# A change to a kernel

A Trainium2 kernel in raw Bass. Each change is traced through the code before it is run; then its result is given, and at the end why.

## The inputs

The reference program's inputs, by name, type and shape:

~~~text
x: float32 [8, 1024, 128]
adj: int32 [8, 1024, 1024]
L0_gnn_W: float32 [256, 128]
L0_gnn_b: float32 [128]
L1_gnn_Wqkv: float32 [384, 128]
L1_gnn_bqkv: float32 [384]
L1_gnn_Wo: float32 [128, 128]
L1_gnn_bo: float32 [128]
L1_gnn_ln1_g: float32 [128]
L1_gnn_ln1_b: float32 [128]
L1_gnn_W1: float32 [512, 128]
L1_gnn_b1: float32 [512]
L1_gnn_W2: float32 [128, 512]
L1_gnn_b2: float32 [128]
L1_gnn_ln2_g: float32 [128]
L1_gnn_ln2_b: float32 [128]
~~~

## The kernel

This version passes the check below. Parts that the changes do not touch are left out, as marked.

~~~python
import concourse.bass as bass
from concourse import mybir
from contextlib import ExitStack
fp32 = mybir.dt.float32
bf16 = mybir.dt.bfloat16
fp16 = mybir.dt.float16
i32 = mybir.dt.int32
fp8 = mybir.dt.float8e5
ALU = mybir.AluOpType
ACT = mybir.ActivationFunctionType
AX = mybir.AxisListType
B, N, C = 8, 1024, 128
P = 128
T = N // P
HALF = N // 2
TH = T // 2
S = 25
LW = 32
DEST, COUNT = 25, 26
HEADS, D = 8, 16
DFF = 4 * C
FC = DFF // P
EPS = 1e-5
SCALE = 1.0 / D ** 0.5
MASKED = -float(2 ** 100)
GROUP = 4
SPAN = P // GROUP
VW = D + 1
UNITS = 4
STEPS = UNITS * T
SAFE = 60.0 / SCALE
CHUNKS = 8
CW = N // CHUNKS
MAGIC = float(0x5F3759DF)
NA = 13
BASE = [16, 11, 10, 9, 8, 7, 6, 5]
CUTS = [[18, 20, S], [12, S], [11, S], [10, S], [9, S], [8, S], [7, S], [6, S]]
PACE = [(15, 3, 0, 21), (21, 3, 1, 24), (25, 3, 0, 28), (28, 3, 2, 31), (32, 3, 0, 34), (35, 3, 1, 37), (38, 3, 0, 39), (43, 3, 2, 45)]
# ... lines 39 to 41 left out
EARLY_FIRSTS = 28
SCATTER_PACE = {2: 20, 3: 47}
SCATTER_LATE = 40
FIRST = 5
AHEAD = 2
SORT_BANK = (2, 1)
L0B, BO = range(2)
G2, B2R, BOR = range(3)
PROJECTIONS = [(0, 0), (1, 0), (1, 1), (0, 1)]
FAR_AT = {0: [(0, 0), (1, 1)], 1: [(2, 0)], 2: [(3, 1), (4, 0)], 4: [(5, 1)], 5: [(6, 2)], 6: [(7, 2)]}
FAR_AT_0 = {0: [(0, 0), (1, 1)], 1: [(2, 0)], 2: [(3, 1), (4, 0)], 4: [(5, 1)], 5: [(6, 0)], 6: [(7, 1)]}
NEAR_0 = [(0, 2), (1, 0), (2, 1), (3, 2), (4, 0), (5, 1), (6, 2), (7, 0)]
NEAR_AT = {17: [(0, 2)], 23: [(1, 2), (2, 0)], 24: [(3, 2), (4, 0)], 25: [(5, 2)], 31: [(6, 1), (7, 2)]}
NEAR_AT_1 = {17: [(0, 2), (1, 0)], 20: [(2, 2)], 21: [(3, 2)], 23: [(4, 2)], 24: [(5, 2)], 25: [(6, 2)], 31: [(7, 2)]}
H_AT = {17: (0, 2), 19: (2, 4), 21: (4, 5), 22: (5, 8)}
H_AT_1 = {22: (0, 4), 23: (4, 8)}
CTXT_AT, EARLY_CTXT_AT = [{3}, {3}], {20}
OUTPROJ_AT, EARLY_OUTPROJ_AT = [{4}, {5}], {21}
NT_AT, EARLY_NT_AT = [{8}, {8}], {25}
HID_AT = [{9: [(0, 0), (1, 1)], 10: [(2, 0), (3, 1)]}, {13: [(0, 1), (1, 2)], 14: [(2, 1), (3, 2)]}]
EARLY_HID_AT = {26: [(0, 1), (1, 2)], 27: [(2, 1), (3, 2)]}
FFN_AT = [{11: 0, 12: 1}, {15: 0, 16: 1}]
EARLY_FFN_AT = {28: 0, 29: 1}
SUM_AT, EARLY_SUM_AT = [{14}, {17}], {31}
PROJ_AT = {26: [(0, 0)], 27: [(1, 1)], 28: [(2, 2)], 29: [(3, 0)]}
PROJ_AT_1 = {28: [(0, 0), (1, 1)], 29: [(2, 2), (3, 0)]}
PROJ_BANK = dict(pair for pairs in PROJ_AT.values() for pair in pairs)
VALUE_BANK = (1, 2)
MASK_AT = {4: [(2, 2)], 7: [(2, 3)], 11: [(2, 4)], 12: [(2, 5)], 15: [(2, 6)], 16: [(2, 7)], 18: [(3, 0)], 21: [(3, 1)]}
MASK_AT_1 = {1: [(2, 0)], 2: [(2, 1)], 4: [(2, 2)], 6: [(2, 3)], 7: [(2, 4)], 11: [(2, 5)], 12: [(2, 6)], 15: [(2, 7)], 18: [(3, 0)], 21: [(3, 1)]}
MASK_AT_0 = {0: [(1, 6)], 1: [(1, 7)], 12: [(2, 0)], 13: [(2, 1)], 15: [(2, 2)], 17: [(2, 3)], 19: [(2, 4)], 20: [(2, 5)], 24: [(2, 6)], 25: [(2, 7)]}
MASK_AT_FRONT = {-2: {0: [(2, t) for t in range(T)]}, -1: {10: [(2, 0), (2, 1), (2, 2), (2, 3)], 24: [(2, 4), (2, 5)]}}
GRAPHS = 3
AGGS = 4
RANK_AT = {0: (-2, 3, 7, 8), 1: (0, 0, 2, 4), 2: (0, 19, 21, None), 3: (1, 11, 12, None)}
def rank_bank(r):
    return 1 if r == 2 else 2
def aggregate_steps(f):
    return {0: (5, 21, 25), 1: (22, 23, 27)}.get(f, (20, 21, 25))
def projections_at(f):
    return PROJ_AT_1 if f == 1 else PROJ_AT
def masks_at(s):
    return MASK_AT_FRONT.get(s, {}) if s < 0 else (MASK_AT_0, MASK_AT_1, MASK_AT)[min(s, 2)]
def near_at(f):
    return ({}, NEAR_AT_1)[f] if f < 2 else NEAR_AT
def rank_steps(r):
    return RANK_AT.get(r, (r - 2, 3, 7, None))
def base_of(f, t):
    return max(BASE[t], FIRST + 1) if f < AHEAD else BASE[t]
def cuts_of(f, t):
    return [c for c in CUTS[t] if c > base_of(f, t)]
def least(f):
    return FIRST if f < AHEAD else 0
def layer_done(p, h):
    return 4 * p + 2 * h + 1
def sum_turned(p, h):
    return 4 * p + 2 * h + 2
def layer_taken(p, h):
    return (2 * p + h) * (TH + 1) + 1
def sum_taken(p, h):
    return (2 * p + h + 1) * (TH + 1)
def tile_landings(f, t):
    return sum(base_of(e, t) for e in range(f + 1))
def firsts(f):
    return (T + 2) * min(f, AHEAD)
def lows(f):
    return firsts(AHEAD) + f - AHEAD + 1
class Chain:
    def __init__(self, eng, sem):
        self.eng, self.sem, self.n = eng, sem, 0
    def step(self, ins):
        ins.then_inc(self.sem, 1)
        self.n += 1
    def settle(self):
        self.eng.wait_ge(self.sem, self.n)
    def link(self, ins):
        self.step(ins)
        self.settle()
def program(nc, x, adj, L0_W, L0_b, Wqkv, bqkv, Wo, bo, ln1_g, ln1_b, W1, b1, W2, b2, ln2_g, ln2_b, out):
    h_rows = nc.dram_tensor("h_rows", [B * (N + 1), C], fp32).ap()
    lists = [nc.dram_tensor("neighbour_lists%d" % k, [N, LW], i32).ap() for k in range(2)]
    pooled = [nc.dram_tensor("pooled_rows%d" % k, [N, C], fp32).ap() for k in range(2)]
    ctx = ExitStack()
    with ctx:
        def sb(name, shape, dt=fp32):
            return ctx.enter_context(nc.sbuf_tensor(name, shape, dt))
        def sem(name):
            return ctx.enter_context(nc.semaphore(name))
# ... lines 130 to 132 left out
        before = sb("before", [P, P], bf16)
        onesb = sb("onesb", [P, P], bf16)
# ... lines 135 to 163 left out
        onehot = sb("onehot", [P, T, COUNT], bf16)
        above = sb("above", [P, T, COUNT], bf16)
        abovesum = sb("abovesum", [P, COUNT], bf16)
# ... lines 167 to 221 left out
        sc = ctx.enter_context(nc.psum_tensor("sc", [P, 4, HALF], fp32))
        cb = ctx.enter_context(nc.psum_tensor("cb", [P, HALF], fp32))
        m = ctx.enter_context(nc.psum_tensor("m", [P, 3, HALF], fp32))
# ... lines 225 to 248 left out
        s_rank_counts = sem("rank_counts")
# ... lines 250 to 307 left out
        ADJ = [s_adj_in0, s_adj_in1]
        VA = [s_va_in0, s_va_in1]
        VA_LOADS = 16 * (2 * GROUP - 1)
        W_LOADS = 16 * (1 + 3 + 1 + FC + 1 + 2 + 2 + 2 * 2 * GROUP + FC + 3 + 1)
        def live(g):
            return 0 <= g < B
        def rows_of(t):
            return t.rearrange("(t p) c -> p t c", p=P)
        def graph(t, g):
            return rows_of(t[g, :, :])
        def table(g):
            return h_rows[g * (N + 1):g * (N + 1) + N, :]
        def keys_of(g, f, kt):
            cols = slice(kt * P, (kt + 1) * P)
            return k_g1[:, f % 2, cols] if g else k_g0[:, cols]
        def keys_in_half(g, f, h):
            cols = slice(h * HALF, (h + 1) * HALF)
            return k_g1[:, f % 2, cols] if g else k_g0[:, cols]
        def queries_of(g, f, qh):
            return q_far[:, f % 2, g, :] if qh else q_near[:, g, :]
        def projected(a, g, h, f):
            if a == 0:
                return queries_of(g, f, h)
            cols = slice(h * HALF, (h + 1) * HALF)
            return k_g1[:, f % 2, cols] if g else k_g0[:, cols]
        def first_row(h):
            return h % GROUP * SPAN + h // GROUP * D
        def closing(s, n, late, early):
            pairs = []
            for h in range(2):
                if live(s - 1) and not (s == B and h == 0) and n in late[h]:
                    pairs.append((s - 1, h, late[h]))
            if s == B - 1 and n in early:
                pairs.append((s, 0, early))
            return pairs
        def first_maxima(f):
            return h2[:, 1, :, :] if f else y
        def first_slots(t):
            return nba[:, t // 2 % 2, t % 2 * FIRST:(t % 2 + 1) * FIRST, :]
        def slots_of(t, i, lo, hi):
            spans = []
            if lo < NA:
                spans.append(nba[:, i % 2, lo:min(hi, NA), :])
            if hi > NA:
                spans.append(nbb[:, max(lo, NA) - NA:hi - NA, :])
            return spans
        with nc.Block() as block:
            @block.sync
            def _(sp):
                def load_list_tile(l, t):
                    i = l * T + t
                    if i >= 2:
                        sp.wait_ge(s_adj_used, i - 1)
                    sp.dma_start(adj_t[:, t % 2, :], adj[l, t * P:(t + 1) * P, :]).then_inc(ADJ[t % 2], 16)
                def load_shift(g, qh):
                    sp.wait_ge(s_nflag, g + 1)
                    wide = sp.value_load(nflag_i[0:1, g % 2:g % 2 + 1], min_val=0, max_val=1)
                    with sp.If(wide > 0):
                        sp.wait_ge(s_gshift, 4 * g + 2 * qh + 2)
                        for h in range(HEADS):
                            q = queries_of(h // GROUP, g, qh)
                            at = h % GROUP * SPAN + (D - first_row(h) % SPAN)
                            sp.dma_start(q[at:at + 1, :], shf[h * TH:(h + 1) * TH, :]).then_inc(s_shift_in, 16)
                    with sp.Else():
                        sp.sem_inc(s_shift_in, 16 * HEADS)
                def turn_values(f, hg):
                    sp.wait_ge(s_v_sb, 2 * f + 2)
                    if f:
                        sp.wait_ge(s_pv, STEPS * f - (0 if hg else T))
                    for a in range(GROUP):
                        at = a * SPAN
                        h = hg * GROUP + a
                        sp.dma_start(va[0:P - at, hg, a, :, :], v_rows[at:P, h, :, :]).then_inc(VA[hg], 16)
                        if a:
                            sp.dma_start(va[P - at:P, hg, a, :, :], v_rows[0:at, h, :, :]).then_inc(VA[hg], 16)
                def sent(f):
                    for k in range(AGGS):
                        sp.wait_ge(s_pooled_out[k], 16 * T // AGGS * (f - 1))
                def store_half(p, h):
                    sp.wait_ge(s_out_ready, 2 * p + h + 1)
                    k = slice(h * TH, (h + 1) * TH)
                    sp.dma_start(graph(out, p)[:, k, :], y2[:, k, :]).then_inc(s_out_stored, 16)
                def store_h_rows(l):
                    sp.wait_ge(s_h_ready, T * (l + 1))
                    if l == 0:
                        sp.wait_ge(s_h_rows_out, 16)
                    sp.dma_start(rows_of(table(l)), xh[:, :, :]).then_inc(s_h_rows_out, 16)
                def load_x1_half(f, h):
                    k = slice(h * TH, (h + 1) * TH)
                    sp.dma_start(x1[:, f % 2, k, :], graph(x, f)[:, k, :]).then_inc(s_x1_in, 16)
                def load_x(l):
                    if l:
                        sp.wait_ge(s_h_rows_out, 16 * (l + 1))
                    sp.dma_start(xh[:, :, :], graph(x, l)).then_inc(s_x_in, 16)
                def load_h(f):
                    if f:
                        sp.wait_ge(s_hT_ready, 2 * f)
                    else:
                        sp.wait_ge(s_h_rows_out, 32)
                    sp.dma_start(hl[:, :, :], rows_of(table(f))).then_inc(s_hl_in, 16)
                def load_pooled(f):
                    sent(f + 1)
                    sp.wait_ge(s_aT_ready, 2 * f)
                    sp.dma_start(ag[:, :, :], rows_of(pooled[f % 2])).then_inc(s_ag_in, 16)
# ... lines 412 to 493 left out
            def paced(f, t, k):
                pace = {1: PACE_1, 2: PACE_2, 3: PACE_3}.get(f, PACE)
                first, a_step, ahead, last = pace[t]
                return 2 * (STEPS * max(f - AHEAD, 0) + min(first + (k - least(f) + ahead) // a_step, last))
            def scatter_paced(r, t):
                if r in SCATTER_PACE:
                    return 2 * (SCATTER_PACE[r] + (t + 2) // 3)
                return 2 * (STEPS * (r - 1 - AHEAD) + SCATTER_LATE + (t + 1) // 3)
            def first_paced(t, k):
                return 2 * ((FIRST * t + k - EARLY_FIRSTS) // 3)
            @block.gpsimd
            def _(pool):
# ... lines 506 to 520 left out
                pool.iota(node_i[:, :], pattern=[[P, T]], base=0, channel_multiplier=1)
                pool.iota(level_i[:, :], pattern=[[1, COUNT]], base=0, channel_multiplier=0).then_inc(s_setup, 1)
                pool.wait_ge(s_setup, 2)
                pool.affine_select(out=head_sum[:, :, :], in_=head_sum[:, :, :], compare_op=ALU.is_ge, fill=0.0, base=D - 1,
# ... lines 525 to 529 left out
                def load_lists(r):
                    pool.wait_ge(s_lists_out, 16 * T * (r + 1 - AHEAD))
                    k = r % 2
                    pool.dma_start(lsorted[:, k, :, :], rows_of(lists[k])).then_inc(s_lists_in, 16)
                def scatter_lists(r):
                    pool.wait_ge(s_ranks, 2 * (r + 1))
                    k = r % 2
                    for t in range(T):
                        pool.wait_ge(s_scores, scatter_paced(r, t))
                        pool.indirect_dma_start(out=lists[k][:, :], out_offset=bass.IndirectOffsetOnAxis(ap=rank_i[:, t:t + 1], axis=0),
                                                in_=lst[:, t, :], in_offset=None).then_inc(s_lists_out, 16)
                def send(f, t):
                    pool.wait_ge(s_pooled, f * T + t + 1)
                    k = f % 2
                    pool.indirect_dma_start(out=pooled[k][:, :], out_offset=bass.IndirectOffsetOnAxis(ap=lsorted[:, k, t, DEST:DEST + 1], axis=0),
                                            in_=agg[:, t % AGGS, :], in_offset=None).then_inc(s_pooled_out[t % AGGS], 16)
                def gather_tile(f, t):
                    i = f * T + t
                    n = pool.value_load(lsorted[0:1, f % 2, t, COUNT:COUNT + 1], min_val=0, max_val=S)
                    def gather(lo, hi, landed):
                        if f < AHEAD and lo < NA and t < 2:
# ... lines 551 to 563 left out
                    def further(lo, cuts):
                        with pool.If(n > lo):
                            gather(lo, cuts[0], s_more[f][t])
                            if len(cuts) > 1:
                                further(cuts[0], cuts[1:])
                    gather(least(f), base_of(f, t), s_pool[t])
                    further(base_of(f, t), cuts_of(f, t))
                def gather_first(f, t):
                    pool.wait_ge(s_first_lists, TH * f + t // 2 + 1)
                    if t >= 4:
                        pool.wait_ge(s_first_pooled, firsts(f) + t - 3)
                    elif f:
                        pool.wait_ge(s_pooled, T * f - 1 + t // 2)
                    for k in range(FIRST):
                        if f and first_paced(t, k) > 0:
                            pool.wait_ge(s_scores, first_paced(t, k))
                        pool.indirect_dma_start(out=first_slots(t)[:, k, :], out_offset=None, in_=h_rows[0:(f + 1) * (N + 1), :],
                                                in_offset=bass.IndirectOffsetOnAxis(ap=first_lst[:, t, k:k + 1], axis=0)).then_inc(s_pool[t], 16)
                def beta2(p):
                    k = p % 2
                    pool.wait_ge(s_h2_ready, 2 * p + 2)
                    nc.gpsimd.tensor_tensor(x1[:, k, :, :], x1[:, k, :, :], rows[:, B2R:B2R + 1, :].to_broadcast([P, T, C]), ALU.add).then_inc(s_x1b, 1)
                for f in range(B):
                    pool.wait_ge(s_h_rows_out, 16 * (f + 2))
# ... lines 588 to 621 left out
            def _(dve):
                ch = Chain(dve, s_chain)
                def moments(src, st, mv, tiles=(0, T)):
                    for t in range(*tiles):
                        ch.step(nc.vector.bn_stats(st[:, t, :], src(t)))
                    ch.settle()
                    for t in range(*tiles):
                        ch.step(nc.vector.bn_aggr(mv[:, t, :], st[:, t, :]))
                    ch.settle()
                def inverse_roots(mv, w, tiles=(0, T)):
                    k = slice(*tiles)
                    mv, w = mv[:, k, :], w[:, :, k]
                    v = mv[:, :, 1]
# ... lines 635 to 647 left out
                def setup():
                    nc.vector.memset(lst[:, :, :], 0)
                    nc.vector.memset(cb[:, :], 0.0).then_inc(s_setup_dve, 1)
                    dve.wait_ge(s_setup, 2)
                    nc.vector.tensor_copy(prio[:, :], first_prio)
                    nc.vector.tensor_copy(ident8[:, :], identf[:, :], saturate=False)
                    nc.vector.tensor_copy(level[:, :], level_i[:, :]).then_inc(s_setup_dve, 1)
                    dve.wait_ge(s_setup_dve, 2)
                def bias_tiles():
# ... lines 657 to 659 left out
                    ch.link(nc.vector.tensor_reduce(packed[:, :], head_sum[:, :, :].rearrange("p h g -> p g h"), AX.X, ALU.add))
                    rows_in = packed[:, :].rearrange("p (a g) -> p a g", a=1).to_broadcast([P, 2, 2])
                    ch.link(nc.vector.tensor_tensor(bqk_abs[:, :, :], bqk[:, :, :], rows_in, ALU.mult))
                    ch.link(nc.vector.tensor_reduce(pmax[:, :], bqk_abs[:, :, :], AX.X, ALU.max, apply_absolute_value=True))
                    ch.link(nc.vector.tensor_copy(bqk_abs[:, :, 0], pmax[:, :]))
                    dve.wait_ge(s_weights_ready, 4)
# ... lines 666 to 673 left out
                def list_tile(l, t):
                    dve.wait_ge(ADJ[t % 2], 16 * (TH * l + t // 2 + 1))
                    if l:
                        dve.wait_ge(s_m1_ready, T * (l - 1) + t + 1)
                    nc.vector.scalar_tensor_tensor(out=keys[:, t, :], in0=adj_t[:, t % 2, :], scalar=0.0, in1=prio[:, :],
                                                   op0=ALU.not_equal, op1=ALU.mult).then_inc(s_adj_used, 1)
                    dve.wait_ge(s_adj_used, l * T + t + 1)
                    for c in range(CHUNKS):
                        ch.step(nc.vector.max(cand[:, t, 8 * c:8 * c + 8], keys[:, t, c * CW:(c + 1) * CW]))
# ... lines 683 to 698 left out
                def find_crowded():
                    ch.settle()
                    eighth = cand[:, :, :].rearrange("p t (c k) -> p t c k", k=8)[:, :, :, 7]
                    ch.link(nc.vector.tensor_reduce(full[:, 1:1 + T], eighth, AX.X, ALU.max))
                    nc.vector.tensor_reduce(full[:, 0:1], full[:, 1:1 + T], AX.X, ALU.max).then_inc(s_full_ready, 1)
# ... lines 704 to 724 left out
                def make_lists(r):
                    ch.link(nc.vector.tensor_scalar(rprod[:, :, 0:S], vals[:, :, 0:S], 0.0, None, ALU.is_gt))
                    ch.link(nc.vector.tensor_reduce(cnt[:, :], rprod[:, :, 0:S], AX.X, ALU.add))
                    levels = level[:, :].rearrange("p (a v) -> p a v", a=1).to_broadcast([P, T, COUNT])
                    counts = cnt[:, :].rearrange("p (t a) -> p t a", a=1).to_broadcast([P, T, COUNT])
                    ch.step(nc.vector.tensor_tensor(above[:, :, :], counts, levels, ALU.is_gt))
                    ch.link(nc.vector.tensor_tensor(onehot[:, :, :], counts, levels, ALU.is_equal))
                    ch.link(nc.vector.tensor_reduce(rprod[:, 0, :], above[:, :, :].rearrange("p t v -> p v t"), AX.X, ALU.add))
                    nc.vector.tensor_copy(abovesum[:, :], rprod[:, 0, :]).then_inc(s_rank_in, 1)
                    node = node_i[:, :].rearrange("p (t a) -> p t a", a=1)
                    count = cnt[:, :].rearrange("p (t a) -> p t a", a=1)
                    if r < AHEAD:
                        ch.step(nc.vector.tensor_scalar(list_rows[:, :, 0:S], vals[:, :, 0:S], -1.0, float(N), ALU.mult, ALU.add))
                        ch.step(nc.vector.tensor_copy(list_rows[:, :, DEST:DEST + 1], node))
                        nc.vector.tensor_copy(list_rows[:, :, COUNT:COUNT + 1], count).then_inc(s_ranks, 1)
                        return
                    if r > AHEAD:
                        dve.wait_ge(s_lists_out, 16 * T * (r - AHEAD))
                    ch.step(nc.vector.tensor_scalar(lst[:, :, 0:S], vals[:, :, 0:S], -1.0, float(N + r * (N + 1)), ALU.mult, ALU.add))
                    ch.step(nc.vector.tensor_copy(lst[:, :, DEST:DEST + 1], node))
                    nc.vector.tensor_copy(lst[:, :, COUNT:COUNT + 1], count).then_inc(s_ranks, 1)
                def list_ranks(r):
                    dve.wait_ge(s_rank_counts, r + 1)
                    dve.wait_ge(s_ranks, 2 * r + 1)
                    ch.settle()
                    ch.link(nc.vector.tensor_tensor(rprod[:, :, :], m[:, rank_bank(r), 0:T * COUNT].rearrange("p (t v) -> p t v", t=T), onehot[:, :, :], ALU.mult))
                    ch.link(nc.vector.tensor_reduce(cnt[:, :], rprod[:, :, :], AX.X, ALU.add))
                    if r >= AHEAD:
# ... lines 753 to 760 left out
                def sorted_lists(r):
                    for h in range(2):
                        dve.wait_ge(s_sorted, 2 * r + h + 1)
                        rows_in = m[:, SORT_BANK[h], 0:TH * (COUNT + 1)].rearrange("p (t v) -> p t v", t=TH)
                        to = lsorted[:, r % 2, h * TH:(h + 1) * TH, :]
                        ch.link(nc.vector.tensor_scalar(to[:, :, 0:S], rows_in[:, :, 0:S], float(r * (N + 1)), None, ALU.add))
                        nc.vector.tensor_copy(to[:, :, S:COUNT + 1], rows_in[:, :, S:COUNT + 1]).then_inc(s_lists_sorted, 1)
                def places():
                    dve.wait_ge(s_lists_sorted, 2)
                    ch.link(nc.vector.tensor_scalar(cnt[:, :], lsorted[:, 0, :, DEST], -1.0, float(N), ALU.mult, ALU.add))
                def turn_rows(t):
                    if t >= 2:
                        dve.wait_ge(s_turned, t - 1)
                    ch.step(nc.vector.tensor_scalar(turn[:, t % 2, :], prio[:, :], cnt[:, t:t + 1], None, ALU.is_equal))
                def first_lists(f, t0):
                    nc.vector.tensor_scalar(first_lst[:, t0:t0 + 2, :], vals[:, t0:t0 + 2, 0:FIRST], -1.0, float(N + f * (N + 1)), ALU.mult, ALU.add).then_inc(s_first_lists, 1)
                def pool_first(f, t0):
                    for t in (t0, t0 + 1):
                        dve.wait_ge(s_pool[t], 16 * (tile_landings(f - 1, t) + FIRST))
                        nc.vector.tensor_reduce(first_maxima(f)[:, t, :], first_slots(t).rearrange("p k c -> p c k"), AX.X, ALU.max).then_inc(s_first_pooled, 1)
                def join_first(f):
# ... lines 782 to 787 left out
                    for h in range(2):
                        k = slice(h * TH, (h + 1) * TH)
                        if f:
                            nc.vector.tensor_tensor(ag[:, k, :], ag[:, k, :], first_maxima(f)[:, k, :], ALU.max).then_inc(s_first_pooled, 1)
                        else:
                            half = aT[:, h * HALF:(h + 1) * HALF]
                            nc.vector.tensor_tensor(half, half, sc[:, h, :], ALU.max).then_inc(s_first_pooled, 1)
                def landed(f, t):
                    i = f * T + t
                    if AGGS <= i < T + AGGS:
                        dve.wait_ge(s_turned, i - AGGS + 1)
                    elif i >= T + AGGS:
                        dve.wait_ge(s_pooled_out[t % AGGS], 16 * ((i - T) // AGGS))
                    dve.wait_ge(s_pool[t], 16 * tile_landings(f, t))
                def low_levels(f):
                    landed(f, 0)
                    nc.vector.tensor_reduce(agg[:, 0, :], nba[:, f * T % 2, :, :].rearrange("p k c -> p c k"), AX.X, ALU.max).then_inc(s_first_pooled, 1)
                def pool_tile(f, t):
# ... lines 806 to 809 left out
                    elif t == 0:
                        dve.wait_ge(s_lists_in, 16 * (f + 1 - AHEAD))
                    n = dve.value_load(lsorted[0:1, f % 2, t, COUNT:COUNT + 1], min_val=0, max_val=S)
                    if t == 0 and f >= AHEAD:
                        dve.wait_ge(s_first_pooled, lows(f))
                    else:
                        landed(f, t)
                    def fold(v):
                        ch.link(nc.vector.tensor_reduce(aggx[:, :], v.rearrange("p k c -> p c k"), AX.X, ALU.max))
                        ch.link(nc.vector.tensor_tensor(a, a, aggx[:, :], ALU.max))
# ... lines 820 to 849 left out
                def context(g, u):
                    qh, hg = divmod(u, 2)
                    dve.wait_ge(s_ctx_rows, UNITS * g + u + 1)
                    c = m[:, 2, :].rearrange("p (t g d) -> p t g d", t=TH, g=GROUP)
                    ch.link(nc.vector.reciprocal(rden[:, :, :], c[:, :, :, D]))
                    rd = rden[:, :, :].rearrange("p t (g a) -> p t g a", a=1).to_broadcast([P, TH, GROUP, D])
                    o = ctxn[:, qh * TH:(qh + 1) * TH, hg * GROUP * D:(hg + 1) * GROUP * D].rearrange("p t (g d) -> p t g d", d=D)
                    nc.vector.tensor_tensor(o, c[:, :, :, 0:D], rd, ALU.mult).then_inc(s_ctxn, 1)
                def residual(p, halves):
                    for h in halves:
                        dve.wait_ge(s_proj_ready, 2 * p + h + 1)
                        k = slice(h * TH, (h + 1) * TH)
                        nc.vector.tensor_tensor(y[:, k, :], h2[:, p % 2, k, :], m[:, h, :].rearrange("p (t c) -> p t c", t=TH), ALU.add).then_inc(s_y_ready, 1)
                    tiles = (halves[0] * TH, (halves[-1] + 1) * TH)
                    dve.wait_ge(s_y_ready, 2 * p + halves[-1] + 1)
                    moments(lambda t: y[:, t, :], st3, mv3, tiles)
                    ch.link(inverse_roots(mv3, nw3, tiles))
                    for t in range(*tiles):
                        nc.vector.tensor_scalar(y[:, t, :], y[:, t, :], nw3[:, 4, t:t + 1], nw3[:, 3, t:t + 1], ALU.mult, ALU.add).then_inc(s_n_ready, 1)
                def add_input(p, h):
                    dve.wait_ge(s_ffn_ready, layer_done(p, h))
                    half = turned[:, h * HALF:(h + 1) * HALF]
                    nc.vector.scalar_tensor_tensor(out=half, in0=m[:, h, :], scalar=b2c[:, 0:1], in1=half, op0=ALU.add, op1=ALU.add).then_inc(s_ffn_used, 1)
                def finish(p, h):
                    tiles = (h * TH, (h + 1) * TH)
                    k = slice(*tiles)
                    def ffn(t):
                        return m[:, h, t % TH * C:(t % TH + 1) * C]
# ... lines 878 to 885 left out
                    dve.wait_ge(s_ffn_used, sum_taken(p, h))
                    ch.link(nc.vector.tensor_tensor(y2[:, k, :], y2[:, k, :], rows[:, G2:G2 + 1, :].to_broadcast([P, TH, C]), ALU.mult))
                    dve.wait_ge(s_x1b, p + 1)
                    nc.vector.tensor_tensor(y2[:, k, :], y2[:, k, :], x1[:, p % 2, k, :], ALU.add).then_inc(s_out_ready, 1)
                def first_norm(l):
                    dve.wait_ge(s_x_in, 16 * (l + 1))
                    moments(lambda t: xh[:, t, :], st1, mv1)
                    inverse_roots(mv1, nw1).then_inc(s_rstd1, 1)
# ... lines 894 to 907 left out
                def bias_ahead(f):
                    dve.wait_ge(s_h2T_ready, 2 * f + 2)
                    ch.link(nc.vector.scalar_tensor_tensor(out=h2[:, f % 2, :, :], in0=h2[:, f % 2, :, :], scalar=0.0,
                                                           in1=rows[:, BOR:BOR + 1, :].to_broadcast([P, T, C]), op0=ALU.max, op1=ALU.add))
                def largest(f, j):
                    a, h = PROJECTIONS[j]
                    dve.wait_ge(s_qk_sb, 8 * f + 2 * j + 2)
                    nc.vector.tensor_reduce(amax[:, a, h:h + 1], m[:, PROJ_BANK[j], :], AX.X, ALU.max, apply_absolute_value=True).then_inc(s_largest, 1)
                def products(f):
                    dve.wait_ge(s_largest, 4 * f + 4)
                    ch.link(nc.vector.tensor_reduce(pmax[:, :], amax[:, :, :], AX.X, ALU.max))
                    ch.link(nc.vector.tensor_tensor(pmax[:, :], pmax[:, :], bqk_abs[:, :, 0], ALU.add))
                    nc.vector.tensor_tensor(prod[:, :], pmax[:, 0:1], pmax[:, 1:2], ALU.mult).then_inc(s_prod_ready, 1)
                def flag(f):
                    dve.wait_ge(s_flag_row, f + 1)
                    ch.link(nc.vector.tensor_reduce(nflag[0:1, :], m[0:1, 0, 0:HEADS], AX.X, ALU.max))
                    nc.vector.tensor_scalar(nflag_i[0:1, f % 2:f % 2 + 1], nflag[0:1, :], SAFE, None, ALU.is_gt).then_inc(s_nflag, 1)
                def wide_maxima(g, qh):
# ... lines 926 to 929 left out
                    with dve.If(wide > 0):
                        for tq in range(TH):
# ... lines 932 to 934 left out
                            for h in range(HEADS):
                                k = h * TH + tq
                                dve.wait_ge(s_gscores, at + HEADS * tq + h + 1)
                                nc.vector.tensor_reduce(shift[:, k:k + 1], sc[:, 2 * (h % 2):2 * (h % 2) + 2, :].rearrange("p a n -> p (a n)"),
                                                        AX.X, ALU.max).then_inc(s_gmax, 1)
                        dve.wait_ge(s_gmax, (2 * g + qh + 1) * (count + TH))
                        nc.vector.tensor_scalar(shift[:, :], shift[:, :], -1.0, None, ALU.mult).then_inc(s_gshift, 1)
                        dve.wait_ge(s_gshift_row, 2 * g + qh + 1)
                        nc.vector.tensor_copy(shf[:, :], sc[0:count, 0, 0:P]).then_inc(s_gshift, 1)
                    with dve.Else():
                        dve.sem_inc(s_gscores, count)
# ... lines 946 to 948 left out
                def lists_of_pair(l, t):
                    list_tile(l, t)
                    list_tile(l, t + 1)
                    merge_pair(t)
# ... lines 953 to 1202 left out
            def _(act):
                def load_weights():
                    act.dma_start(w_l0[:, :, :], L0_W.rearrange("(a p) o -> p a o", p=P)).then_inc(s_w_in, 16)
                    for j in range(3):
                        act.dma_start(wstage[:, j * C:(j + 1) * C], Wqkv[j * C:(j + 1) * C, :]).then_inc(s_w_in, 16)
                    act.dma_start(wstage[:, 3 * C:4 * C], Wo[:, :]).then_inc(s_w_in, 16)
                    for j in range(FC):
                        act.dma_start(wstage[:, (4 + j) * C:(5 + j) * C], W1[j * C:(j + 1) * C, :]).then_inc(s_w_in, 16)
                    act.dma_start(wstage[:, 8 * C:12 * C], W2[:, :]).then_inc(s_w_in, 16)
                def load_vectors():
                    for j, v in ((G2, ln2_g), (B2R, ln2_b)):
                        act.dma_start(rows[:, j, :], v.rearrange("(a n) -> a n", a=1).to_broadcast([P, C])).then_inc(s_w_in, 16)
                    for j, v in ((L0B, L0_b), (BO, bo)):
                        act.dma_start(stage_rows[:, j, :], v.rearrange("(a n) -> a n", a=1).to_broadcast([P, C])).then_inc(s_w_in, 16)
                    act.wait_ge(s_setup, 3)
                    for a in range(2):
                        for g in range(2):
                            for h in range(GROUP):
                                at = a * C + (g * GROUP + h) * D
                                row = first_row(g * GROUP + h)
                                act.dma_start(bqk[row:row + D, a, g:g + 1], bqkv[at:at + D].rearrange("(p a) -> p a", a=1)).then_inc(s_w_in, 16)
                    for j in range(FC):
# ... lines 1225 to 1229 left out
                def setup():
                    act.wait_ge(s_setup, 3)
                    for a in range(2):
                        act.wait_ge(s_weights_ready, 1)
                        nc.scalar.activation(wqk[:, a, :].rearrange("p (h g d) -> p g h d", g=2, d=D),
                                             sc[:, 0, a * C:(a + 1) * C].rearrange("p (g h d) -> p g h d", g=2, d=D), ACT.Copy)
                    nc.scalar.activation(wv[:, :], sc[:, 0, 2 * C:3 * C], ACT.Copy)
                    nc.scalar.activation(woT[:, :], sc[:, 0, 3 * C:4 * C], ACT.Copy).then_inc(s_wT_sb, 1)
                    act.wait_ge(s_weights_ready, 2)
                    nc.scalar.activation(w1T[:, :], sc[:, 1, :], ACT.Copy).then_inc(s_wT_sb, 1)
                    act.wait_ge(s_weights_ready, 3)
                    nc.scalar.activation(w2T[:, :, :], sc[:, 2, :].rearrange("p (c o) -> p c o", c=FC), ACT.Copy).then_inc(s_wT_sb, 1)
                def half_out(dst, bank, ready, n, done, func=ACT.Copy):
                    act.wait_ge(ready, n)
                    nc.scalar.activation(dst, m[:, bank, :], func).then_inc(done, 1)
                def norm_out(p, h):
                    act.wait_ge(s_nT_ready, 2 * p + h + 1)
                    nc.scalar.activation(turned[:, h * HALF:(h + 1) * HALF], m[:, h, :], ACT.Identity, bias=ln1_col[:, 1:2], scale=ln1_col[:, 0:1]).then_inc(s_nT_sb, 1)
                def halves_out(dst, g, ready, done, func=ACT.Copy):
                    for h in range(2):
                        half_out(dst[:, h * HALF:(h + 1) * HALF], h, ready, 2 * g + h + 1, done, func)
                def bar(g, kt, bank, half, counts, done):
                    act.wait_ge(counts, T * g + kt + 1)
                    nc.scalar.activation(barred[:, kt, half * HALF:(half + 1) * HALF], m[:, bank, :], ACT.Relu, bias=1.0, scale=-1.0).then_inc(done, 1)
                def exps(g, n):
                    i = STEPS * g + n
                    for pair in range(2):
                        act.wait_ge(s_scores, 2 * i + pair + 1)
                        if i >= 2 and pair == 0:
                            act.wait_ge(s_pv, i - 1)
                        nc.scalar.activation(probs[:, i % 2, 2 * pair:2 * pair + 2, :], sc[:, 2 * pair:2 * pair + 2, :], ACT.Exp, scale=SCALE).then_inc(s_probs, 1)
                def context_out(g, u):
                    act.wait_ge(s_pv, STEPS * g + T * (u + 1))
                    if UNITS * g + u:
                        act.wait_ge(s_ctx_rows, UNITS * g + u)
                    nc.scalar.activation(ctx_raw[:, :], cb[:, :], ACT.Copy).then_inc(s_ctx_sb, 1)
                def mask_tile(f, t):
                    act.wait_ge(s_adj_used, T * f + t + 1)
                    nc.scalar.activation(m1[:, f % GRAPHS, t, :], keys[:, t, :], ACT.Copy, saturate=False).then_inc(s_m1_ready, 1)
                def first_norm(l, t):
                    if t == 0:
                        act.wait_ge(s_rstd1, l + 1)
                    nc.scalar.activation(xh[:, t, :], xh[:, t, :], ACT.Relu, bias=nw1[:, 3, t:t + 1], scale=nw1[:, 4, t:t + 1]).then_inc(s_h_ready, 1)
                def hidden(p, c, bank):
                    half, k = divmod(c, FC)
                    act.wait_ge(s_hid_ready, 2 * FC * p + c + 1)
                    if half and k == 0:
                        act.wait_ge(s_ffn_ready, layer_done(p, 0))
                    nc.scalar.activation(hid[:, k, :], m[:, bank, :], ACT.Relu, bias=b1c[:, k:k + 1]).then_inc(s_hid_sb, 1)
                def projection(f, j, bank):
                    a, h = PROJECTIONS[j]
                    act.wait_ge(s_qk_ready, 4 * f + j + 1)
                    for g in range(2):
                        nc.scalar.activation(projected(a, g, h, f), m[:, bank, :], ACT.Identity, bias=bqk[:, a, g:g + 1], scale=packed[:, g:g + 1]).then_inc(s_qk_sb, 1)
                def value_rows(f, h):
                    act.wait_ge(s_v_ready, 2 * f + h + 1)
                    if f and h == 0:
                        act.wait_ge(s_va_in0, VA_LOADS * f)
                        act.wait_ge(s_va_in1, VA_LOADS * f)
                    nc.scalar.activation(v_rows[:, :, h * TH:(h + 1) * TH, 0:D].rearrange("p g t d -> p t g d"),
                                         m[:, VALUE_BANK[h], :].rearrange("p (t g d) -> p t g d", t=TH, d=D), ACT.Copy).then_inc(s_v_sb, 1)
# ... lines 1291 to 1341 left out
                                value_rows(f, 1)
                            for j, bank in projections_at(f).get(n, ()):
                                projection(f, j, bank)
            @block.tensor
            def _(pe):
                freed = [None, None, None]
                def refill(bank):
                    if freed[bank]:
                        pe.wait_ge(*freed[bank])
                def bias_rows(bank, j):
                    nc.tensor.matmul(m[:, bank, :], onesb[:, :], bias_t[:, j:j + 1, :].to_broadcast([P, TH, C]), start=True, stop=False)
                def transposes(bank, src, done):
                    refill(bank)
                    for t in range(TH):
                        last = nc.tensor.transpose(m[:, bank, t * C:(t + 1) * C], src[:, t, :], identf[:, :])
                    last.then_inc(done, 1)
                def setup():
                    pe.wait_ge(s_w_in, W_LOADS)
                    pe.wait_ge(s_setup, 3)
                    for g in range(3):
                        for j in range(4):
                            k = 4 * g + j
                            last = nc.tensor.transpose(sc[:, g, j * C:(j + 1) * C], wstage[:, k * C:(k + 1) * C], identf[:, :])
                        last.then_inc(s_weights_ready, 1)
                    pe.wait_ge(s_wT_sb, 3)
                def value_bias():
                    pe.wait_ge(s_setup_dve, 3)
                    nc.tensor.matmul(m[:, 1, 0:C], bv_wide, woT[:, :], start=True, stop=True).then_inc(s_weights_ready, 1)
                    freed[1] = (s_setup_dve, 4)
                def count_edges(f, kt, bank, half, counts):
                    pe.wait_ge(s_m1_ready, T * f + (T if half else max(kt + 1, TH)))
                    refill(bank)
                    o = m[:, bank, :]
                    nc.tensor.matmul(o, ident8[:, :], m1[:, f % GRAPHS, kt, half * HALF:(half + 1) * HALF], start=True, stop=False)
                    if kt // TH == half:
                        a = kt % TH * P
                        nc.tensor.matmul(o[:, a:a + P], ident8[:, :], ident8[:, :], start=False, stop=False)
                    for j in range(TH):
                        last = nc.tensor.matmul(o[:, j * P:(j + 1) * P], m1[:, f % GRAPHS, half * TH + j, kt * P:(kt + 1) * P], ident8[:, :],
                                                start=False, stop=(j == TH - 1))
                    last.then_inc(counts, 1)
                def rank_counts(r):
                    pe.wait_ge(s_rank_in, r + 1)
                    bank = rank_bank(r)
                    refill(bank)
                    for t in range(T):
                        o = m[:, bank, t * COUNT:(t + 1) * COUNT]
                        nc.tensor.matmul(o, onesb[:, :], abovesum[:, :], start=True, stop=False)
                        for e in range(t):
                            nc.tensor.matmul(o, onesb[:, :], onehot[:, e, :], start=False, stop=False)
                        last = nc.tensor.matmul(o, before[:, :], onehot[:, t, :], start=False, stop=True)
                    last.then_inc(s_rank_counts, 1)
                    freed[bank] = (s_ranks, 2 * (r + 1))
                def wide_scores(g, qh):
                    pe.wait_ge(s_nflag, g + 1)
                    wide = pe.value_load(nflag_i[0:1, g % 2:g % 2 + 1], min_val=0, max_val=1)
                    pe.br_lt(wide, 1, on_true="ready_%d_%d" % (g, qh), on_false="wide_%d_%d" % (g, qh))
                    with nc.body("wide_%d_%d" % (g, qh), valid_engines=[mybir.EngineType.PE]):
                        wide_pass(g, qh)
                    nc.switch_bb("ready_%d_%d" % (g, qh))
                def wide_pass(g, qh):
                    count = HEADS * TH
                    at = (2 * g + qh) * (count + TH)
                    i0 = STEPS * g + 2 * T * qh
                    if i0:
                        pe.wait_ge(s_probs, 2 * i0)
                    pe.wait_ge(s_far_ready if qh else s_near_ready, T * (g + 1))
                    with pe.Fori(0, TH) as tq:
                        for h in range(HEADS):
                            a = h % GROUP * SPAN
                            pe.wait_ge(s_gmax, tq * (HEADS + 1) + (1 + at + max(h - 1, 0)))
                            for half in range(2):
                                o = sc[:, 2 * (h % 2) + half, :]
                                k = keys_in_half(h // GROUP, g, half)
                                nc.tensor.matmul(o, q_tile[a:a + SPAN, h // GROUP, :], k[a:a + SPAN, :], start=True, stop=False)
                                for t in range(TH):
                                    last = nc.tensor.matmul(o[:, t * P:(t + 1) * P], barred[:, half * TH + t, bass.ds(tq * P + qh * HALF, P)], negident[:, a:a + P],
                                                            start=False, stop=(t == TH - 1))
                            last.then_inc(s_gscores, 1)
                    pe.wait_ge(s_gshift, 4 * g + 2 * qh + 1)
                    nc.tensor.transpose(sc[0:count, 0, 0:P], shift[:, :], identf[:, :]).then_inc(s_gshift_row, 1)
                    pe.wait_ge(s_shift_in, 16 * HEADS * (2 * g + qh + 1))
                    pe.br("ready_%d_%d" % (g, qh))
                def scores(g, n):
                    i = STEPS * g + n
                    u, kt = divmod(n, T)
                    qh, hg = divmod(u, 2)
                    if i:
                        pe.wait_ge(s_probs, 2 * i)
                    if n == 0:
                        pe.wait_ge(s_qk_sb, 8 * (g + 1))
                    if u == 0:
                        pe.wait_ge(s_near_ready, T * g + kt + 1)
                    if u == 2:
                        pe.wait_ge(s_far_ready, T * g + kt + 1)
                    k, q = keys_of(hg, g, kt), queries_of(hg, g, qh)
                    for a in range(GROUP):
                        part = slice(a * SPAN, (a + 1) * SPAN)
                        nc.tensor.matmul(sc[:, a, :], k[part, :], q[part, :], start=True, stop=False)
                    for a in range(GROUP):
                        for c in range(GROUP):
                            b = slice((c + a) % GROUP * SPAN, ((c + a) % GROUP + 1) * SPAN)
                            last = nc.tensor.matmul(sc[c * SPAN:(c + 1) * SPAN, a, :], negident[b, b], barred[b, kt, qh * HALF:(qh + 1) * HALF],
                                                    start=False, stop=True)
                        if a % 2:
                            last.then_inc(s_scores, 1)
                def contexts(i):
                    g, n = divmod(i, STEPS)
                    u, kt = divmod(n, T)
                    pe.wait_ge(s_probs, 2 * i + 2)
                    if i == 0:
                        pe.wait_ge(s_setup_dve, 1)
                    if n in (0, T):
                        pe.wait_ge(VA[u], VA_LOADS * (g + 1))
                    if kt == 0 and UNITS * g + u:
                        pe.wait_ge(s_ctx_sb, UNITS * g + u)
                    for a in range(GROUP):
                        last = nc.tensor.matmul(cb[a * SPAN:a * SPAN + VW, :], va[:, u % 2, a, kt, :], probs[:, i % 2, a, :],
                                                start=(kt == 0), stop=(kt == T - 1))
                    last.then_inc(s_pv, 1)
                def sort_lists(r):
                    pe.wait_ge(s_rank_rows, r + 1)
                    for h, bank in enumerate(SORT_BANK):
                        refill(bank)
                        for t in range(TH):
                            o = m[:, bank, t * (COUNT + 1):(t + 1) * (COUNT + 1)]
                            for e in range(T):
                                last = nc.tensor.matmul(o, keys[:, e, (h * TH + t) * P:(h * TH + t + 1) * P], list_rows[:, e, :],
                                                        start=(e == 0), stop=(e == T - 1))
                        last.then_inc(s_sorted, 1)
                        freed[bank] = (s_lists_sorted, 2 * r + h + 1)
                def turn_pooled():
                    for t in range(T):
                        pe.wait_ge(s_pooled, t + 1)
                        for h in range(2):
                            last = nc.tensor.matmul(sc[:, h, :], agg[:, t % AGGS, :], turn[:, t % 2, h * HALF:(h + 1) * HALF], start=(t == 0), stop=(t == T - 1))
                        last.then_inc(s_turned, 1)
                def context_rows(g, u):
                    pe.wait_ge(s_ctx_sb, UNITS * g + u + 1)
                    refill(2)
                    for t in range(TH):
                        last = nc.tensor.transpose(m[:, 2, t * P:(t + 1) * P], ctx_raw[:, t * P:(t + 1) * P], identf[:, :])
                    last.then_inc(s_ctx_rows, 1)
                    freed[2] = (s_ctxn, UNITS * g + u + 1)
                def project(p, h):
                    refill(h)
                    pe.wait_ge(s_ctxT_sb, 2 * p + h + 1)
                    for t in range(TH):
                        cols = slice((h * TH + t) * P, (h * TH + t + 1) * P)
                        last = nc.tensor.matmul(m[:, h, t * C:(t + 1) * C], turned[:, cols], woT[:, :], start=True, stop=True)
                    last.then_inc(s_proj_ready, 1)
                    freed[h] = (s_y_ready, 2 * p + h + 1)
                def turn_context(p, h):
                    pe.wait_ge(s_ctxn, UNITS * p + 2 * h + 2)
                    transposes(h, ctxn[:, h * TH:(h + 1) * TH, :], s_ctxT_ready)
                    freed[h] = (s_ctxT_sb, 2 * p + h + 1)
                def turn_norm(p, h):
                    pe.wait_ge(s_n_ready, T * p + (h + 1) * TH)
                    transposes(h, y[:, h * TH:(h + 1) * TH, :], s_nT_ready)
                    freed[h] = (s_nT_sb, 2 * p + h + 1)
                def hidden(p, c, bank):
                    half, k = divmod(c, FC)
                    pe.wait_ge(s_nT_sb, 2 * p + half + 1)
                    refill(bank)
                    nc.tensor.matmul(m[:, bank, :], w1T[:, k * P:(k + 1) * P], turned[:, half * HALF:(half + 1) * HALF], start=True, stop=True).then_inc(s_hid_ready, 1)
                    freed[bank] = (s_hid_sb, 2 * FC * p + c + 1)
                def forward(p, half, part):
                    if part == 0:
                        refill(half)
                    for k in range(2 * part, 2 * part + 2):
                        pe.wait_ge(s_hid_sb, 2 * FC * p + half * FC + k + 1)
                        last = nc.tensor.matmul(m[:, half, :], w2T[:, k, :], hid[:, k, :], start=(k == 0), stop=(k == FC - 1))
                    if part:
                        last.then_inc(s_ffn_ready, 1)
                    freed[half] = (s_ffn_used, layer_taken(p, half))
                def turn_sum(p, h):
                    refill(h)
                    for t in range(TH):
                        last = nc.tensor.transpose(m[:, h, t * C:(t + 1) * C], turned[:, (h * TH + t) * P:(h * TH + t + 1) * P], identf[:, :])
                    last.then_inc(s_ffn_ready, 1)
                    freed[h] = (s_ffn_used, sum_taken(p, h))
                def linear(f, h):
# ... lines 1524 to 1529 left out
                    for t in range(TH):
                        cols = slice((h * TH + t) * P, (h * TH + t + 1) * P)
                        o = m[:, h, t * C:(t + 1) * C]
                        nc.tensor.matmul(o, hT[:, cols], w_l0[:, 0, :], start=False, stop=False)
                        last = nc.tensor.matmul(o, aT[:, cols], w_l0[:, 1, :], start=False, stop=(t == TH - 1))
                    last.then_inc(s_lin_ready, 1)
                    freed[h] = (s_lin_used, 2 * f + h + 1)
                def value_rows(f):
                    for h in range(2):
                        bank = VALUE_BANK[h]
                        refill(bank)
                        pe.wait_ge(s_h2T_sb, 2 * f + h + 1)
                        for t in range(TH):
                            cols = slice((h * TH + t) * P, (h * TH + t + 1) * P)
                            last = nc.tensor.matmul(m[:, bank, t * C:(t + 1) * C], h2T[:, cols], wv[:, :], start=True, stop=True)
                        last.then_inc(s_v_ready, 1)
                        freed[bank] = (s_v_sb, 2 * f + h + 1)
                def projection(f, j, bank):
# ... lines 1548 to 1550 left out
                    if a == 0:
                        nc.tensor.matmul(m[:, bank, :], wqk[:, a, :], half, start=True, stop=True).then_inc(s_qk_ready, 1)
                    else:
                        tiles = half.rearrange("p (t n) -> p t n", t=TH)
                        for c in range(GROUP):
                            b = slice(c * SPAN, (c + 1) * SPAN)
                            o = m[b, bank, :].rearrange("p (t n) -> p t n", t=TH)
                            at = c * SPAN
                            last = nc.tensor.matmul(o[:, :, 0:P - at], wqk[:, a, b], tiles[:, :, at:P], start=True, stop=True)
                            if c:
                                last = nc.tensor.matmul(o[:, :, P - at:P], wqk[:, a, b], tiles[:, :, 0:at], start=True, stop=True)
                        last.then_inc(s_qk_ready, 1)
                    freed[bank] = (s_largest, 4 * f + j + 1)
                setup()
                for s in range(-3, B + 1):
                    g, p, f, r, l = s, s - 1, s + 1, s + 2, s + 3
                    for n in range(STEPS):
# ... lines 1568 to 1615 left out
                        if live(f):
# ... lines 1617 to 1644 left out
                            if n == 30:
                                value_rows(f)
                                pe.wait_ge(s_prod_ready, f + 1)
                                refill(0)
                                nc.tensor.matmul(m[0:1, 0, 0:HEADS], prod[:, 0:1], head_sum[:, :, :].rearrange("p h g -> p (h g)"), start=True, stop=True).then_inc(s_flag_row, 1)
                                freed[0] = (s_nflag, f + 1)
                        for e, h, _ in closing(s, n, SUM_AT, EARLY_SUM_AT):
                            turn_sum(e, h)
_INS = ['x', 'adj', 'L0_gnn_W', 'L0_gnn_b', 'L1_gnn_Wqkv', 'L1_gnn_bqkv', 'L1_gnn_Wo', 'L1_gnn_bo', 'L1_gnn_ln1_g', 'L1_gnn_ln1_b',
        'L1_gnn_W1', 'L1_gnn_b1', 'L1_gnn_W2', 'L1_gnn_b2', 'L1_gnn_ln2_g', 'L1_gnn_ln2_b']
_OUTS = [((B, N, C), 'float32')]
def kernel(**inputs):
# ... lines 1657 to 1659 left out
    from concourse.bass_utils import run_bass_kernel_spmd as _run
    nc = _bacc.Bacc("TRN2", target_bir_lowering=False, num_devices=1)
    arrays, args = {}, []
    for name in _INS:
        a = _np.ascontiguousarray(inputs[name])
        arrays[f"in_{name}_dram"] = a
        args.append(nc.dram_tensor(f"in_{name}_dram", a.shape, _mybir.dt.from_np(a.dtype), kind="ExternalInput").ap())
    for i, (shape, dtype) in enumerate(_OUTS):
        dt = _mybir.dt.from_np(_np.dtype(dtype))
        args.append(nc.dram_tensor(f"out_{i}_dram", shape, dt, kind="ExternalOutput").ap())
# ... lines 1670 to 1673 left out
~~~

## The check

Each version is built for the chip and then run in the instruction-level simulator with its race detector on. The run must end, and the outputs must be finite and agree with the reference within bounds. A version can fail by a data race, a semaphore race, a deadlock, NaN or inf, wrong values, a read of memory that it has not written, or a refusal by the build. The simulator fills memory that was never written with NaN and refuses most reads of bytes that still belong to an earlier tile.

## Change 1, to the kernel above

~~~diff
--- before.py
+++ after.py
@@ -1437,9 +1437,11 @@
                     k, q = keys_of(hg, g, kt), queries_of(hg, g, qh)
                     for a in range(GROUP):
                         part = slice(a * SPAN, (a + 1) * SPAN)
-                        nc.tensor.matmul(sc[:, a, :], k[part, :], q[part, :], start=True, stop=False)
+                        for c in range(GROUP):
+                            cols = slice(c * SPAN, (c + 1) * SPAN)
+                            nc.tensor.matmul(sc[cols, a, :], k[part, cols], q[part, :], start=True, stop=False)
                     for a in range(GROUP):
-                        for c in range(GROUP):
+                        for c in (GROUP - 1, 0, 1, 2):
                             b = slice((c + a) % GROUP * SPAN, ((c + a) % GROUP + 1) * SPAN)
                             last = nc.tensor.matmul(sc[c * SPAN:(c + 1) * SPAN, a, :], negident[b, b], barred[b, kt, qh * HALF:(qh + 1) * HALF],
                                                     start=False, stop=True)
~~~

### Trace

1. The diff has two hunks, both in `scores(g, n)` on the tensor queue. Hunk (a): each score matmul of shape 32 rows x 128 key columns x 512 queries becomes four of 32 x 32 x 512. Each writes `sc[cols, a, :]` from `k[part, cols]` and `q[part, :]`, with `start=True, stop=False`. Hunk (b): the mask loop's `c` order becomes 3, 0, 1, 2. Touched are `sc` banks 0 to 3, `k_g0`/`k_g1`, the queries, `barred`, `negident` and `s_scores`. No buffer or semaphore is added.

2. Operands. `keys_of` returns `k_g0[:, kt*P:(kt+1)*P]` or `k_g1[:, f % 2, cols]`, both two-dimensional with 128 columns. `k[part, cols]` is therefore 32 x 32, at most columns 96:128. The output starts at partition 0, 32, 64 or 96 and fills 512 fp32, one bank. Start partitions 32a and 32c give tile (32a, 32c), a legal position; the mask matmuls use such tiles too. `cols` is local to `scores` and shadows nothing read later there.

3. Values. Could splitting break the rotated key layout? `projection` stores for span c the columns `tiles[:, :, at:P]` and then `0:at`, at = 32c. In bank a, output partition j thus holds key (j + 32a) mod 128. The new call sends key column 32c + x of span a to partition 32c + x of bank a, as the single wide call did. The mask takes b = (c + a) % 4: for a=1, c=3, partitions 96:128 hold keys 0:32 and b is 0:32. The layout agrees.

4. Written bits. Does the second `start=True` in a bank, on c=1, clear what c=0 has set? The Trainium skill (PSUM page) says first_mm clears the bank only on the 32-partition quadrants the output touches. c=0 touches quadrant 0 and c=1 quadrant 1, so neither disturbs the other. Every quadrant of every bank gets exactly one start before its mask with `start=False`, which adds. The four calls for bank 0 cover partitions 0:128, leaving nothing unwritten.

5. Row tiles in one bank. Scores for bank a all come from row tile a: a=0 uses (0,0) to (0,3), a=3 uses (3,0) to (3,3). No two row tiles meet in one bank among the scores.

6. Scores against masks. Bank 0 quadrant 3 is written by score (0,3) from row tile 0, then by the first mask, a=0 c=3, b=3, from row tile 3. Can both be in flight? The mask needs sub-array (3,3), just used by the last score issued, a=3 c=3, with different weights. Matmuls start and end in program order by the skill's tensor engine page, so once that last score has ended, score (0,3) has ended too. The new first mask thus sits behind all sixteen scores, and every later mask starts no earlier.

7. Masks against each other. For a=0 the pairs (row, quadrant) are (3,3), (0,0), (1,1), (2,2); for a=1 they are (0,3), (1,0), (2,1), (3,2); for a=3 they are (2,3), (3,0), (0,1), (1,2). Each bank and quadrant has exactly one mask. Different row tiles do share a bank in different quadrants; clean runs on differing quadrants are what the skill reports for pairs of engines, and its two-TensorE error was measured on one bank x quadrant. This set of pairs is the one the old order had, permuted.

8. Increment. `last` for a=1 is now c=2 instead of c=3, still the last issued matmul of bank 1. In-order completion makes it cover banks 0 and 1; a=3 covers 2 and 3. `s_scores` still rises by 2 per step: 2i+1 releases pair 0 in `exps`, and 2i+2 releases pair 1.

9. Reuse of `sc`. For i=1 the scores wait `s_probs` >= 2, both exps of step 0, which themselves waited on `s_scores` 1 and 2. A middle step i=40 waits 80 and the last, 255, waits 510. The new first matmul stands behind the same wait. At n=0 `s_qk_sb` >= 8(g+1) covers keys and queries, and `s_near_ready`/`s_far_ready` cover `barred`. On `probs`, `contexts` is unchanged.

10. Neighbours. `wide_pass` ends in a transpose and a wait on `s_shift_in`, ahead of the scores; `turn_pooled` uses `sc` and its reader in `join_first` is partly left out, but the change moves no wait there. The driver lines placing `scores` are left out as well.

11. Weighing: no fault was found. The riskiest access is the first mask, row tile 3 into bank 0 quadrant 3 after score (0,3) of row tile 0. It closes through `for c in (GROUP - 1, 0, 1, 2)`, which puts it on the last score's sub-array. The forecast is a pass, with some doubt left about how strictly row tiles are checked.

Verdict before the run: it passes the check (chance of passing: 84 in 100).

### Result

The version failed with a data race.

~~~text
PsumBankConflict: PSUM bank conflict (core 0): PE WRITE(sc) and the earlier PE WRITE(sc) both use PSUM bank 0, partitions 96-127, and nothing orders them: the earlier instruction is PE instruction #253 and engine PE is only synchronized with PE instructions through #249. PSUM collision: two Tensor Engine matmuls from different row tiles (stationary operands at SBUF partitions 0 and 96, tiling mode 32x32) write the same PSUM bank quadrant (partitions 96-127 and 96-127) without ordering. The PE array runs different row tiles of one tiling mode concurrently; on trn2 this is NRT error 1004 (PSUM_COLLISION) at 4 or more fp32 columns per matmul and silently wrong sums at 1-2 columns.
Prior Instruction I-21499 :  PE Matmult out=[dt.float32@sc_set+196608:[[2048, 32], [1, 512]]] in=[dt.float32@q_near_set:[[1024, 32], [1, 512]], dt.float32@k_g0_set+96:[[1024, 32], [1, 32]]] start_tensor_calc=True stop_tensor_calc=False tile_size=(32, 32) tile_position=(0, 96) 
Current Instruction I-21512 :  PE Matmult out=[dt.float32@sc_set+196608:[[2048, 32], [1, 512]]] in=[dt.bfloat16@barred_set+786432:[[8192, 32], [1, 512]], dt.bfloat16@negident_set+21600:[[224, 32], [1, 32]]] start_tensor_calc=False stop_tensor_calc=True tile_size=(32, 32) tile_position=(96, 96) 
~~~

## Trying a fix

The message pairs #253, the score a=0, c=3 at `tile_position=(0, 96)`, with the first mask at (96, 96). Both write `sc` bank 0, partitions 96-127, and PE is synchronized only through #249. Recounted, 16 scores run from #250 to #265 and that mask is thirteen matmuls after #253. The added `c` loop put scores into the masks' 32x32 mode; score row tile is a, mask row tile (c + a) % 4, so 12 of 16 pairs differ. The mask order only chose the first report. A repair needs one completion wait or an explicit drain between the two groups. No semaphore is left to allocate and `exps` counts `s_scores`, but `s_turned` is idle by then: `turn_pooled` raises it T = 8 times on PE, likely before any score, since the first layer needs its result.

~~~diff
--- before.py
+++ after.py
@@ -1440,5 +1440,7 @@
                         for c in range(GROUP):
                             cols = slice(c * SPAN, (c + 1) * SPAN)
-                            nc.tensor.matmul(sc[cols, a, :], k[part, cols], q[part, :], start=True, stop=False)
+                            last = nc.tensor.matmul(sc[cols, a, :], k[part, cols], q[part, :], start=True, stop=False)
+                    last.then_inc(s_turned, 1)
+                    pe.wait_ge(s_turned, T + i + 1)
                     for a in range(GROUP):
                         for c in (GROUP - 1, 0, 1, 2):
~~~

Each step's masks now wait for its last score, and in-order completion covers the other fifteen. `s_turned` goes from 8 to 264. The printed DVE waits ask for at most 8, and the new increments follow the counted ones on PE, so they cannot disturb those waits. The risk is a left-out use of `s_turned` or a different call order: too few increments would deadlock. The mask pairs themselves are the original ones, so a second conflict is unlikely. Chance of passing: 86 in 100.

The patched version passed the check.

The pass confirms that one completion wait between scores and masks cures the conflict; the patched version was not run on a chip. It also holds back the four c=0 masks, which share their score's row tile, and makes `s_turned` count two things. "No semaphore is left to allocate" cannot be read from the printed lines. That `turn_pooled` comes first was a guess at left-out lines, and the run bears it out.

## Why change 1 failed

The deciding rule is in the message and on the Trainium skill's PSUM page: different row tiles of one tiling mode may not write one bank quadrant unordered, and software must order them. In the passing kernel the score wrote 128 partitions from 32 rows, so its mode differed from the masks'. That difference is likely what protected these lines. The page measured error 1004 for such pairs of writes; this exact sequence on a chip is not run.

The trace in hindsight. Step 6 found the exact pair and closed it wrongly: "The new first mask thus sits behind all sixteen scores". It does in issue order, and in-order completion says what follows once the last score has ended, but nothing made the mask wait for that end. A shared sub-array is a timing estimate, and the checker does not credit it. Step 11 repeats the error where it rests the riskiest access on the new mask order. The patched version uses the same in-order completion soundly: an increment on the last score is awaited before the first mask.

Comparing shapes would have shown the change before the run: old output `sc[:, a, :]`, new output `sc[cols, a, :]`, beside masks on `sc[c * SPAN:(c + 1) * SPAN, a, :]`. Step 2 noted that the masks use such tiles too, but no step compared the tiling modes of the two loops before and after the change.

Step 5 settled the scores among themselves and could not settle scores against masks. Step 7 was right that each bank and quadrant gets one mask. Those pairs stayed as they were, and the patched version passed with them. The counts in steps 3, 8 and 9 hold.

To carry over. When a matmul is split into smaller tiles, compare its tiling mode with that of the other matmuls into the same bank and quadrant. If the modes are equal while the row tiles differ, queue order does not count as ordering; a wait on the completion of the earlier matmul, or of one issued after it, does.
